# A change to a kernel

A Trainium2 kernel in Tile for eight cores. Each change is traced through the code before it is run; then its result is given, and at the end why.

## The inputs

From the reference program:

~~~python
kernel_name = 'mk_perceiver_d1_seqx_r4_9c0083'
~~~

The reference program's inputs, by name, type and shape, before any split over the cores:

~~~text
x: bfloat16 [2, 256, 256]
ctx_1024: bfloat16 [2, 4096, 256]
L0_xattn_w_q: bfloat16 [256, 1024]
L0_xattn_w_k: bfloat16 [256, 1024]
L0_xattn_w_v: bfloat16 [256, 1024]
L0_xattn_w_o: bfloat16 [1024, 256]
L0_attn_Wq: bfloat16 [256, 1024]
L0_attn_Wkv: bfloat16 [256, 2048]
L0_attn_Wo: bfloat16 [1024, 256]
L0_attn_pre_proj: bfloat16 [16, 16]
L0_attn_post_proj: bfloat16 [16, 16]
L0_attn_mem_k: bfloat16 [16, 16, 64]
L0_attn_mem_v: bfloat16 [16, 16, 64]
L0_ffn_w_gate: bfloat16 [768, 256]
L0_ffn_w_up: bfloat16 [768, 256]
L0_ffn_w_down: bfloat16 [256, 768]
~~~

## The kernel

This version passes the check below. Parts that the changes do not touch are left out, as marked.

~~~python
from concourse import bass, mybir
from concourse.libnrt import (
    PhysicalAddress,
    get_dma_mask_from_physical,
    logical_to_physical_core_id,
)
BF = mybir.dt.bfloat16
F32 = mybir.dt.float32
I16 = mybir.dt.int16
U16 = mybir.dt.uint16
ALU = mybir.AluOpType
ACTF = mybir.ActivationFunctionType
AX = mybir.AxisListType
POOL = mybir.EngineType.Pool
ALL8 = [list(range(8))]
QMAX = 32767.0
SAFE = 60.0
def input_shard_spec():
    grp = ("core_b", "hbm")
    all8 = ("core_a", "core_b", "hbm")
    return {
        "x": ("core_a", None, None),
        "ctx_1024": ("core_a", "hbm", None),
        "L0_xattn_w_q": (None, grp),
        "L0_xattn_w_k": (None, grp),
        "L0_xattn_w_v": (None, grp),
        "L0_ffn_w_gate": (all8, None),
        "L0_ffn_w_up": (all8, None),
        "L0_ffn_w_down": (all8, None),
    }
def _peers(arm):
    me = arm.logical % 8
    base = arm.logical - me
    out = []
    for r in range(8):
        phys = logical_to_physical_core_id(base + r, arm.node_id_4, trn_type="TRN2")
        out.append((r, phys, PhysicalAddress.from_phys(phys)))
    return me, int(arm) % 128, out
def _engine_sets(src, peers, wanted):
    legal = {r: get_dma_mask_from_physical(src, phys) for r, phys, _ in peers if r in wanted}
    far = [r for r in wanted if legal[r] != 0xFFFF]
# ... lines 42 to 55 left out
    return masks
def _transfer(mask, src, dst, pa, sem):
    return bass.RemoteDMATransfer(
        dma_engine_mask=mask,
        srcs=[src],
        dsts=[bass.Dst(dst, rid=pa.rid, pnc=pa.pnc, write_sem=sem)],
    )
def kernel(tc, ins, outs):
# ... lines 64 to 67 left out
    V, S, T, G, SP = nc.vector, nc.scalar, nc.tensor, nc.gpsimd, nc.sync
    r_v = V.partition_id() % 4
    r_sp = SP.partition_id() % 4
    with tc.sbuf_pool(name="main", bufs=1) as mp:
        ctxn = mp.tile([128, 16, 256], BF, name="ctxn")
        cv = ctx[0].rearrange("(p c) d -> p c d", c=16)
        xt = mp.tile([128, 2, 256], BF, name="xt")
        wq = mp.tile([128, 2, 256], BF, name="wq")
        wk = mp.tile([128, 2, 256], BF, name="wk")
        wv = mp.tile([128, 2, 256], BF, name="wv")
        SP.dma_start(out=xt[:], in_=x[0].rearrange("(c p) d -> p c d", p=128))
        S.dma_start(out=ctxn[:, 0:4, :], in_=cv[:, 0:4, :])
        SP.dma_start(out=wk[:], in_=ins["L0_xattn_w_k"][:, :].rearrange("(c p) n -> p c n", p=128))
        S.dma_start(out=ctxn[:, 4:8, :], in_=cv[:, 4:8, :])
# ... lines 82 to 85 left out
        wgu = mp.tile([96, 2, 256], BF, name="wgu")
        SP.dma_start(out=wgu[:, 0, :], in_=ins["L0_ffn_w_gate"][:, :])
        SP.dma_start(out=wgu[:, 1, :], in_=ins["L0_ffn_w_up"][:, :])
        wdn = mp.tile([32, 768], BF, name="wdn")
        SP.dma_start(out=wdn[:], in_=ins["L0_ffn_w_down"][:, :])
        idb = mp.tile([128, 128], BF, name="idb")
        G.memset(idb[:], 0.0)
        G.affine_select(out=idb[:], in_=idb[:], compare_op=ALU.not_equal, fill=1.0, base=0,
                        pattern=[[-1, 128]], channel_multiplier=1)
        mhalf = mp.tile([128, 2], F32, name="mhalf")
        G.memset(mhalf[:], -0.5)
        warm = mp.tile([128, 2], F32, name="warm")
        S.activation(warm[:], mhalf[:], ACTF.Exp)
        VA = mp.tile([128, 32, 4, 65], BF, name="VA")
        ctxT = mp.tile([128, 4, 2, 512], BF, name="ctxT")
        ctxR = [mp.tile([128, 2, 2, 512], BF, name=f"ctxR{h}") for h in range(2)]
        def layernorm(src, dst, tag):
            p, n = src[0].shape[0], len(src)
            st = mp.tile([p, n, 6], F32, name=f"st{tag}")
            mv = mp.tile([p, n, 2], F32, name=f"mv{tag}")
            ve = mp.tile([p, n], F32, name=f"ve{tag}")
            rs = mp.tile([p, n], F32, name=f"rs{tag}")
            for k in range(n):
                V.bn_stats(out=st[:, k, :], in_=src[k])
                V.bn_aggr(out=mv[:, k, :], in_=st[:, k, :])
            V.tensor_scalar(ve[:], mv[:, :, 1], 1e-5, None, ALU.add)
            G.tensor_tensor(rs[:], ve[:], mhalf[0:p, 0:n], ALU.pow)
            def apply(k):
                V.tensor_scalar(dst[k], src[k], mv[:, k, 0:1], rs[:, k : k + 1], ALU.subtract, ALU.mult)
            return apply
        KT = mp.tile([128, 2, 4096], BF, name="KT")
        qT = mp.tile([128, 2, 256], BF, name="qT")
        xn = mp.tile([128, 2, 256], BF, name="xn")
        xnT = mp.tile([128, 2, 256], BF, name="xnT")
        on = mp.tile([128, 2, 4, 64], BF, name="on")
        oT = [mp.tile([128, 2, 128], BF, name=f"oT{t}") for t in range(2)]
        wTg = mp.tile([128, 4, 96], BF, name="wTg")
        wTd = mp.tile([128, 6, 32], BF, name="wTd")
        oT_all = [mp.tile([128, 4, 2, 128], BF, name=f"oT_all{t}") for t in range(2)]
        wt_all_gu = mp.tile([128, 4, 8, 96], BF, name="wt_all_gu")
        wt_all_d = mp.tile([128, 8, 6, 32], BF, name="wt_all_d")
        mx_all = mp.tile([5, 8], F32, name="mx_all")
        yall = mp.tile([64, 8, 256], BF, name="yall")
        sg = mp.tile([96, 2, 8], F32, name="sg")
        rg = mp.tile([96, 2, 8], F32, name="rg")
        tg = mp.tile([96, 2, 8, 32], F32, name="tg")
        qg = mp.tile([96, 2, 8, 32], I16, name="qg")
        dg = mp.tile([96, 2, 8, 32], BF, name="dg")
        sd = mp.tile([32, 24], F32, name="sd")
        rd = mp.tile([32, 24], F32, name="rd")
        td = mp.tile([32, 24, 32], F32, name="td")
        qd = mp.tile([32, 24, 32], I16, name="qd")
        dd = mp.tile([32, 24, 32], BF, name="dd")
# ... lines 139 to 155 left out
        wo = mp.tile([128, 8, 256], BF, name="wo")
        aWq = mp.tile([128, 2, 1024], BF, name="aWq")
        aWkv = mp.tile([128, 2, 2048], BF, name="aWkv")
        aWo = mp.tile([128, 8, 256], BF, name="aWo")
        preE = mp.tile([128, 16], BF, name="preE")
        postE = mp.tile([128, 16], BF, name="postE")
        memk = mp.tile([16, 16, 64], BF, name="memk")
        memv = mp.tile([128, 16, 64], BF, name="memv")
        xown = mp.tile([64, 256], BF, name="xown")
        idf = mp.tile([128, 128], F32, name="idf")
        KT2 = mp.tile([128, 8, 272], BF, name="KT2")
        V2 = mp.tile([96, 3, 1024], BF, name="V2")
        xT2 = mp.tile([128, 2, 272], BF, name="xT2")
        Qbd = mp.tile([128, 8, 8, 4, 8], BF, name="Qbd")
        Pm = mp.tile([128, 8, 288], BF, name="Pm")
        m8 = mp.tile([128, 8], F32, name="m8")
        BDpre = mp.tile([128, 16, 8], BF, name="BDpre")
        BDpost = mp.tile([128, 16, 8], BF, name="BDpost")
        m8s = mp.tile([128, 8], F32, name="m8s")
        i4 = mp.tile([128, 8], F32, name="i4")
        c4 = mp.tile([128, 8], F32, name="c4")
        q4 = mp.tile([128, 1], F32, name="q4")
        tpos = mp.tile([128, 35], F32, name="tpos")
        cm = mp.tile([128, 35], BF, name="cm")
        cmask = mp.tile([128, 32], BF, name="cmask")
        gate = []
        late = mybir.DependencyInfo(mybir.DependencyClass.Sync, mybir.DependencyReason.DATA)
        def late_pool():
            G.memset(memv[:], 0.0)
            G.tensor_copy(idf[:], idb[:])
            G.memset(yall[:], 0.0)
            G.memset(xT2[:, :, 0:16], 0.0)
            G.memset(Qbd[:], 0.0)
            G.memset(Pm[:], 0.0)
            G.iota(i4[:], pattern=[[4, 8]], base=0, channel_multiplier=0, allow_small_or_imprecise_dtypes=True)
            G.iota(tpos[:], pattern=[[1, 35]], base=-3, channel_multiplier=0, allow_small_or_imprecise_dtypes=True)
        def late_dma(**kw):
            tc.add_manual_dep(SP.dma_start(**kw).ins, gate[3].ins.name, late, reason="behind the ctx exchange")
        def late_loads():
            late_dma(out=wo[:], in_=ins["L0_xattn_w_o"][:, :].rearrange("(c p) n -> p c n", p=128))
            late_dma(out=aWq[:], in_=ins["L0_attn_Wq"][:, :].rearrange("(c p) n -> p c n", p=128))
            late_dma(out=aWkv[:], in_=ins["L0_attn_Wkv"][:, :].rearrange("(c p) n -> p c n", p=128))
            late_dma(out=aWo[:], in_=ins["L0_attn_Wo"][:, :].rearrange("(c p) n -> p c n", p=128))
            pre, post = ins["L0_attn_pre_proj"], ins["L0_attn_post_proj"]
            for src, dst in ((pre, preE), (post, postE)):
                late_dma(out=dst[:], in_=src[:, :].unsqueeze(1).broadcast_to([16, 8, 16]))
            late_dma(out=memk[:], in_=ins["L0_attn_mem_k"][:, :, :].rearrange("h m d -> m h d"))
            late_dma(out=memv[0:16, :, :], in_=ins["L0_attn_mem_v"][:, :, :].rearrange("h m d -> m h d"))
            late_dma(
                out=xown[:],
                in_=x[0].rearrange("(i r) d -> r i d", r=4)[bass.ds(r_sp, 1), :, :].rearrange("o i d -> (o i) d"),
            )
        def late_constants(bank):
            V.tensor_reduce(m8[:], idf[:].rearrange("p (h i) -> p i h", i=8), AX.X, ALU.add)
            V.tensor_scalar(m8s[:], m8[:], 0.125, None, ALU.mult)
            m8sb = m8s[:].unsqueeze(1).broadcast_to([128, 16, 8])
            m8b = m8[:].unsqueeze(1).broadcast_to([128, 16, 8])
            G.tensor_tensor(BDpre[:], preE[:].unsqueeze(2).broadcast_to([128, 16, 8]), m8sb, ALU.mult)
            G.tensor_tensor(BDpost[:], postE[:].unsqueeze(2).broadcast_to([128, 16, 8]), m8b, ALU.mult)
            V.tensor_tensor(c4[:], i4[:], m8[:], ALU.mult)
            V.tensor_reduce(q4[:], c4[:], AX.X, ALU.add)
            V.tensor_scalar(cm[:], tpos[:], q4[:], -1e30, ALU.is_gt, ALU.mult)
            V.tensor_copy(cmask[:], cm[:, bass.ds(3 - r_v, 32)])
            mk = bank.tile([128, 8, 16], BF, name="pj", tag="pj")
            for c in range(8):
                T.transpose(mk[:, c, :], memk[:, 2 * c : 2 * c + 2, :], idb[0:16, 0:16])
            V.tensor_copy(KT2[:, :, 0:16], mk[:])
        with (
            tc.psum_pool(name="ps_sc", bufs=2) as psc,
            tc.psum_pool(name="ps_acc", bufs=1) as pacc,
            tc.psum_pool(name="ps_pj", bufs=2) as ppj,
            tc.sbuf_pool(name="ptp", bufs=4) as ptp,
        ):
            kmx = mp.tile([128, 2, 8], BF, name="kmx")
            kbd = mp.tile([128, 2, 2], BF, name="kbd")
            qabs = mp.tile([128, 2, 256], BF, name="qabs")
            okc = mp.tile([128, 1], F32, name="okc")
            okj = mp.tile([128, 8], F32, name="okj")
            one1 = mp.tile([128, 1], F32, name="one1")
            flag = mp.tile([1, 1], mybir.dt.int32, name="flag")
            def bound_keys():
                G.memset(kbd[:], 0.0)
                for hf in range(2):
                    sl = slice(64 * hf, 64 * hf + 64)
                    V.tensor_reduce(kbd[sl, :, hf], kmx[sl, :, :], AX.X, ALU.max, apply_absolute_value=True)
                S.activation(qabs[:], qT[:], ACTF.Abs)
            def bound_check():
                bd = ppj.tile([128, 8], F32, name="pj", tag="pj")
                for q in range(2):
                    for pr in range(2):
                        o = 4 * q + 2 * pr
                        T.matmul(bd[:, o : o + 2], lhsT=qabs[:, pr, 128 * q : 128 * q + 128], rhs=kbd[:, pr, :],
                                 start=True, stop=True, skip_group_check=True)
                V.tensor_scalar(okj[:], bd[:], 8.0 * SAFE, None, ALU.is_le, ALU.add, accum_out=okc[:])
            def bound_flag():
                tot = ppj.tile([1, 1], F32, name="pj", tag="pj")
                T.matmul(tot[:], lhsT=okc[:], rhs=one1[:], start=True, stop=True)
                V.tensor_scalar(flag[:], tot[:], 1023.5, None, ALU.is_lt)
            def exact_softmax():
                ks = mp.tile([128, 4096], BF, name="ks")
                vs = mp.tile([128, 32, 65], BF, name="vs")
                qs = mp.tile([128, 128], BF, name="qs")
                ax = mp.tile([128, 8, 65], F32, name="ax")
                mj = mp.tile([128, 4], F32, name="mj")
                nm = mp.tile([128, 1], F32, name="nm")
                hm = mp.tile([128, 2], F32, name="hm")
                G.memset(hm[:], 0.0)
                for hf in range(2):
                    G.memset(hm[64 * hf : 64 * hf + 64, hf : hf + 1], 1.0)
                def score_block(j):
                    sc = psc.tile([128, 1024], F32, name="sc", tag="sc")
                    for b in range(2):
                        T.matmul(sc[:, 512 * b : 512 * b + 512], lhsT=qs[:],
                                 rhs=ks[:, 1024 * j + 512 * b : 1024 * j + 512 * b + 512],
                                 start=True, stop=True, skip_group_check=True)
                    return sc
                with tc.For_i(0, 8) as i:
                    pr, pq = i // 4, i // 2
                    hf = i % 2
                    V.tensor_scalar(qs[:], qT[:].rearrange("p a (q n) -> p (a q) n", q=2)[:, bass.ds(pq, 1), :]
                                    .rearrange("p o n -> p (o n)"), hm[:, bass.ds(hf, 1)], None, ALU.mult)
                    V.tensor_copy(ks[:], KT[:, bass.ds(pr, 1), :].rearrange("p o n -> p (o n)"))
                    V.tensor_copy(vs[:], VA[:, :, bass.ds(pr * 2 + hf, 1), :].rearrange("p c o e -> p c (o e)"))
                    pa = ppj.tile([128, 65], F32, name="pj", tag="pj")
                    for j in range(4):
                        V.tensor_reduce(mj[:, j : j + 1], score_block(j)[:], AX.X, ALU.max)
                    V.tensor_reduce(nm[:], mj[:], AX.X, ALU.max)
                    V.tensor_scalar(nm[:], nm[:], -0.125, None, ALU.mult)
                    for j in range(4):
                        sc = score_block(j)
                        pe = ptp.tile([128, 1024], BF, name="pt", tag="pt")
                        S.activation(pe[:], sc[:], ACTF.Exp, bias=nm[:], scale=0.125)
                        tp = ppj.tile([128, 1024], BF, name="pj", tag="pj")
                        for c in range(8):
                            T.transpose(tp[:, 128 * c : 128 * c + 128], pe[:, 128 * c : 128 * c + 128], idb[:])
                        pt = ptp.tile([128, 1024], BF, name="pt", tag="pt")
                        V.tensor_copy(pt[:], tp[:])
                        for c in range(8):
                            T.matmul(pa[:], lhsT=pt[:, 128 * c : 128 * c + 128], rhs=vs[:, 8 * j + c, :],
                                     start=(j == 0 and c == 0), stop=(j == 3 and c == 7))
                    V.tensor_copy(ax[:, bass.ds(i, 1), :].rearrange("p o n -> p (o n)"), pa[:])
                for q in range(2):
                    for pr in range(2):
                        V.tensor_copy(acc[q][:, 2 * pr : 2 * pr + 2, :], ax[:, 4 * pr + 2 * q : 4 * pr + 2 * q + 2, :])
            def unit_src(u):
                h, o = u // 2, u % 2
                t = ctxT[:, h, :, :] if h < 4 else ctxR[(h - 4) // 2][:, h % 2, :, :]
                return lambda k, a, n: t[:, k, 256 * o + a : 256 * o + a + n]
            def k_proj(u, evac):
                src = unit_src(u)
                kp = ppj.tile([128, 2, 256], F32, name="pj", tag="pj")
                for pr in range(2):
                    for k in range(2):
                        T.matmul(kp[:, pr, :], lhsT=wk[:, k, 128 * pr : 128 * pr + 128], rhs=src(k, 0, 256),
                                 start=k == 0, stop=k == 1)
                gate.append(evac(KT[:, :, 256 * u : 256 * u + 256], kp[:]))
            def key_max(u):
                if u % 2:
                    V.tensor_reduce(kmx[:, :, u // 2], KT[:, :, 256 * u - 256 : 256 * u + 256], AX.X, ALU.max,
                                    apply_absolute_value=True)
            def v_proj(u, evac):
                src = unit_src(u)
                vp = ppj.tile([128, 2, 4, 64], F32, name="pj", tag="pj")
                for c in range(2):
                    for k in range(2):
                        T.matmul(vp[:, c, :, :], lhsT=src(k, 128 * c, 128), rhs=wv[:, k, :], start=k == 0, stop=k == 1)
                evac(VA[:, 2 * u : 2 * u + 2, :, 0:64], vp[:])
            acc = [pacc.tile([128, 4, 65], F32, name=f"acc{q}") for q in range(2)]
            pts = {}
            def scores(ch):
                sc = psc.tile([128, 2, 2, 256], F32, name="sc", tag="sc")
                for pr in range(2):
                    for hf in range(2):
                        T.matmul(sc[:, hf, pr, :],
                                 lhsT=KT[64 * hf : 64 * hf + 64, pr, 128 * ch : 128 * ch + 128],
                                 rhs=qT[64 * hf : 64 * hf + 64, pr, :], start=True, stop=True,
                                 skip_group_check=True)
                pt = ptp.tile([128, 2, 2, 256], BF, name="pt", tag="pt")
                S.activation(pt[:], sc[:], ACTF.Exp, scale=0.125)
                pts[ch] = pt
            def pv(ch, qs=(0, 1)):
                pt = pts[ch]
                for q in qs:
                    for pr in range(2):
                        for hf in range(2):
                            h = 2 * pr + hf
                            T.matmul(acc[q][:, h, :], lhsT=pt[:, hf, pr, 128 * q : 128 * q + 128], rhs=VA[:, ch, h, :],
                                     start=(ch == 0 and h == 0), stop=(ch == 31), skip_group_check=True)
            def ctx_transpose(h, tp):
                for c in range(4):
                    for k in range(2):
                        T.transpose(tp[:, k, 128 * c : 128 * c + 128],
                                    ctxn[:, 4 * h + c, 128 * k : 128 * k + 128], idb[:])
            sched = {mybir.EngineType.PE, mybir.EngineType.DVE, mybir.EngineType.Activation}
            with tc.manual_schedule(engines=sched):
                xn_apply = layernorm([xt[:, k, :] for k in range(2)], [xn[:, k, :] for k in range(2)], "x")
                tq = [psc.tile([128, 2, 2, 512], BF, name="sc", tag="sc") for _ in range(2)]
# ... lines 353 to 358 left out
                k_proj(0, V.tensor_copy)
                tp = ppj.tile([128, 2, 256], BF, name="pj", tag="pj")
# ... lines 361 to 366 left out
                qp = ppj.tile([128, 2, 256], F32, name="pj", tag="pj")
# ... lines 368 to 384 left out
            G.memset(VA[:, :, :, 64:65], 1.0)
            G.memset(one1[:], 1.0)
            late_pool()
            with tc.manual_schedule(engines=sched):
                for u in range(1, 2):
                    k_proj(u, V.tensor_copy)
                key_max(1)
                for u in range(16):
                    scores(2 * u)
                    scores(2 * u + 1)
                    if u + 2 < 16:
                        k_proj(u + 2, V.tensor_copy)
                    if u == 0:
                        v_proj(0, V.tensor_copy)
                    if u == 1:
                        late_loads()
                    if u > 0:
                        pv(2 * u - 1)
                    if u + 1 < 16:
                        v_proj(u + 1, S.copy if u % 2 else V.tensor_copy)
                    if u > 0 and deq:
                        deq.pop(0)()
                    if u + 2 < 16:
                        key_max(u + 2)
                    if u == 10:
                        tp = ppj.tile([128, 576], BF, name="pj", tag="pj")
# ... lines 411 to 419 left out
                    if u == 12:
                        late_constants(ppj)
                    if u == 13:
                        bound_keys()
                    if u == 14:
                        bound_check()
                    if u < 15:
                        pv(2 * u)
                bound_flag()
                for q in range(2):
                    pv(30, (q,))
                    pv(31, (q,))
# ... lines 432 to 434 left out
            with tc.manual_schedule(engines=sched):
                rden = mp.tile([128, 2, 4], F32, name="rden")
                for q in range(2):
                    V.reciprocal(rden[:, q, :], acc[q][:, :, 64])
                    V.tensor_tensor(on[:, q, :, :], acc[q][:, :, 0:64],
                                    rden[:, q, :].unsqueeze(2).broadcast_to([128, 4, 64]), ALU.mult)
                for q in range(2):
                    tp = ppj.tile([128, 2, 128], BF, name="pj", tag="pj")
                    for pr in range(2):
                        T.transpose(tp[:, pr, :], on[:, q, 2 * pr : 2 * pr + 2, :], idb[:])
                    (V.tensor_copy if q else S.copy)(oT[q][:], tp[:])
        with tc.collective(replica_groups=ALL8, shared_outs=[wt_all_gu[:], wt_all_d[:]], sems=1, stream="w") as cc:
            (rw,) = cc.sems
            inc = 0
# ... lines 449 to 468 left out
        with tc.psum_pool(name="ps_x2", bufs=1) as px2, tc.psum_pool(name="ps2", bufs=7) as p2:
            def bank(shape, dt=F32):
                return p2.tile(shape, dt, name="bk", tag="bk")
            oTo = mp.tile([128, 8, 64], BF, name="oTo")
            xTo = mp.tile([128, 2, 64], BF, name="xTo")
            x1n = mp.tile([128, 2, 256], BF, name="x1n")
            negm = mp.tile([128, 8], F32, name="negm")
            ssum = mp.tile([128, 8], F32, name="ssum")
            rsum = mp.tile([128, 8], F32, name="rsum")
            BDg = mp.tile([128, 8, 128], BF, name="BDg")
            AT = mp.tile([96, 3, 8, 128], BF, name="AT")
            oT2 = [mp.tile([128, 4, 64], BF, name=f"oT2{i}") for i in range(2)]
            x2p = px2.tile([64, 256], F32, name="x2p")
            def k_half(t, i, evac):
                kp = bank([128, 4, 128])
                for c4 in range(4):
                    for k in range(2):
                        c = 4 * i + c4
                        T.matmul(kp[:, c4, :], lhsT=aWkv[:, k, 128 * c : 128 * c + 128],
                                 rhs=xT2[:, k, 16 + 128 * t : 144 + 128 * t], start=k == 0, stop=k == 1)
                evac(KT2[:, 4 * i : 4 * i + 4, 16 + 128 * t : 144 + 128 * t], kp[:])
            def v_block(jc, n):
                m = (96, 96, 80)[jc]
                vp = bank([96, 512])
                if jc == 0:
                    T.matmul(vp[0:m, :], lhsT=idb[:, 0:96], rhs=memv[:, 8 * n : 8 * n + 8, :], start=True, stop=False)
                for k in range(2):
                    T.matmul(vp[0:m, :], lhsT=xT2[:, k, 96 * jc : 96 * jc + m],
                             rhs=aWkv[:, k, 1024 + 512 * n : 1024 + 512 * n + 512],
                             start=(k == 0 and jc > 0), stop=k == 1)
                return lambda evac: evac(V2[0:m, jc, 512 * n : 512 * n + 512], vp[0:m, :])
            def dots(groups):
# ... lines 501 to 511 left out
                ds_ = mp.tile([128, o], BF, name=f"ds{groups[0]}")
                return spans, dp, ds_
            xps = {}
            def mix(spans, ds_):
                xp = bank(ds_.shape)
                T.matmul(xp[:], lhsT=BDpre[:], rhs=ds_[:], start=True, stop=False, skip_group_check=True)
                for g, o, n in spans:
                    T.matmul(xp[:, o + n - 32 : o + n], lhsT=idb[:], rhs=cmask[:], start=False,
                             stop=True, skip_group_check=True)
                    xps[g] = xp[:, o : o + n]
            def rowmax(g):
                V.tensor_reduce(negm[:, g : g + 1], xps[g], AX.X, ALU.max, negate=True)
            def expo(g):
                S.activation(Pm[:, g, 0 : 48 + 32 * g], xps[g], ACTF.Exp, bias=negm[:, g : g + 1],
                             accum_out=ssum[:, g : g + 1])
            def rden2(g, eng):
                V.reciprocal(rsum[:, g : g + 2], ssum[:, g : g + 2])
                for k in (g + 1, g):
                    eng.tensor_scalar(BDg[:, k, :], BDpost[:].rearrange("p k i -> p (k i)"), rsum[:, k : k + 1], None,
                                      ALU.mult)
            def attn_t(j0, j1, g0, g1, evac):
                ap = bank([96, j1 - j0, g1 - g0, 128])
                for jc in range(j0, j1):
                    for g in range(g0, g1):
                        T.matmul(ap[:, jc - j0, g - g0, :], lhsT=Pm[:, g, 96 * jc : 96 * jc + 96],
                                 rhs=BDg[:, g, :], start=True, stop=True, skip_group_check=True)
                evac(AT[:, j0:j1, g0:g1, :], ap[:])
            with tc.manual_schedule(engines=sched):
# ... lines 540 to 635 left out
                for c in range(8):
                    T.matmul(x2p[:], lhsT=oT2[c // 4][:, c % 4, :], rhs=aWo[:, c, :], start=False, stop=c == 7)
            hf32 = mp.tile([64, 1, 256], F32, name="hf32")
            layernorm([x2p[:]], [hf32[:, 0, :]], "x2")(0)
            wdv = wt_all_d[:].rearrange("p r c e -> p c r e")
            hTp = bank([128, 128])
            for k in range(2):
                T.transpose(hTp[:, 64 * k : 64 * k + 64], hf32[:, 0, 128 * k : 128 * k + 128], idf[0:64, 0:64])
            def gate_up(hT):
                gu = []
                for t in range(2):
                    pp = bank([128, 384])
                    for c in range(6):
                        for k in range(2):
                            w = wt_all_gu[:, 2 * t + k, :, :].rearrange("p r e -> p (r e)")
                            T.matmul(pp[:, 64 * c : 64 * c + 64], lhsT=w[:, 128 * c : 128 * c + 128],
                                     rhs=hT[:, 64 * k : 64 * k + 64], start=k == 0, stop=k == 1)
                    gu.append(pp)
                return gu
            st5 = mp.tile([128, 5], F32, name="st5")
            hT0 = mp.tile([128, 128], BF, name="hT0")
            V.tensor_copy(hT0[:], hTp[:])
            V.tensor_reduce(st5[:, 0:1], hTp[:], AX.X, ALU.max, apply_absolute_value=True)
            g0p, u0p = gate_up(hT0)
            th0 = mp.tile([128, 384], F32, name="th0")
            ag = mp.tile([128, 384], F32, name="ag")
            au = mp.tile([128, 384], F32, name="au")
            sl0 = mp.tile([128, 384], F32, name="sl0")
            pr0 = mp.tile([128, 384], F32, name="pr0")
            S.activation(th0[:], g0p[:], ACTF.Tanh, scale=0.5)
            S.activation(ag[:], g0p[:], ACTF.Abs)
            S.activation(au[:], u0p[:], ACTF.Abs)
# ... lines 668 to 673 left out
            mp5 = bank([5, 128])
            T.transpose(mp5[:], st5[:], idf[:])
            m5 = mp.tile([5, 1], F32, name="m5")
            V.tensor_reduce(m5[:], mp5[:], AX.X, ALU.max)
            with tc.collective(replica_groups=ALL8, shared_outs=[mx_all[:]], sems=1, stream="m") as cc:
                (rm,) = cc.sems
# ... lines 680 to 686 left out
            gm = mp.tile([5, 1], F32, name="gm")
            V.tensor_reduce(gm[:], mx_all[:], AX.X, ALU.max)
            bp = bank([128, 5])
            T.matmul(bp[:], lhsT=gm[:].broadcast_to([5, 128]), rhs=idf[0:5, 0:5], start=True, stop=True)
            sv = mp.tile([128, 5], F32, name="sv")
            iv = mp.tile([128, 5], F32, name="iv")
            V.tensor_scalar(sv[:, 0:3], bp[:, 0:3], 1.0 / QMAX, 1e-12, ALU.mult, ALU.max)
            V.tensor_scalar(sv[:, 3:5], bp[:, 3:5], 0.5 / QMAX, 1e-12, ALU.mult, ALU.max)
            V.reciprocal(iv[:], sv[:])
            s_h, s_u, s_g, s_2, s_o = (sv[:, k : k + 1] for k in range(5))
            i_h, i_u, i_g, i_2, i_o = (iv[:, k : k + 1] for k in range(5))
            hi = mp.tile([128, 128], I16, name="hi")
            V.tensor_scalar(hi[:], hTp[:], i_h, None, ALU.mult)
            hT1 = mp.tile([128, 128], BF, name="hT1")
            V.tensor_scalar(hT1[:], hi[:], s_h, None, ALU.mult)
            k4 = mp.tile([128, 3], F32, name="k4")
# ... lines 703 to 706 left out
            gi = mp.tile([128, 384], I16, name="gi")
            th1 = mp.tile([128, 384], F32, name="th1")
            su = mp.tile([128, 384], U16, name="su")
            ui = mp.tile([128, 384], I16, name="ui")
            g2 = mp.tile([128, 384], I16, name="g2")
            oi = mp.tile([128, 384], I16, name="oi")
            ob = mp.tile([128, 384], BF, name="ob")
# ... lines 714 to 726 left out
            x2s = mp.tile([64, 256], F32, name="x2s")
            S.copy(x2s[:], x2p[:])
            ysb = mp.tile([64, 256], BF, name="ysb")
# ... lines 730 to 742 left out
~~~

## The check

Each version is built for the chip and then run in the instruction-level simulator with its race detector on. The run must end, and the outputs must be finite and agree with the reference within bounds. A version can fail by a data race, a semaphore race, a deadlock, NaN or inf, wrong values, a read of memory that it has not written, or a refusal by the build. The simulator fills memory that was never written with NaN and refuses most reads of bytes that still belong to an earlier tile. Tile gives a tile its slot at its first write; tiles of one tag take their slots in the order in which the code first writes them, while other ready work may be reordered; a deadlock over slots is found when the kernel is built.

## Change 1, to the kernel above

~~~diff
--- before.py
+++ after.py
@@ -14,6 +14,7 @@
 POOL = mybir.EngineType.Pool
 ALL8 = [list(range(8))]
 QMAX = 32767.0
+DIRECT = (4, 5, 12, 13, 14, 15)
 SAFE = 60.0
 def input_shard_spec():
     grp = ("core_b", "hbm")
@@ -94,9 +95,13 @@
                         pattern=[[-1, 128]], channel_multiplier=1)
         mhalf = mp.tile([128, 2], F32, name="mhalf")
         G.memset(mhalf[:], -0.5)
+        pid4 = mp.tile([128, 4], F32, name="pid4")
+        pid1 = mp.tile([128, 1], F32, name="pid1")
+        G.memset(pid4[:], 0.0)
+        V.tensor_copy(pid1[:], pid4[:, bass.ds(r_v, 1)])
         warm = mp.tile([128, 2], F32, name="warm")
         S.activation(warm[:], mhalf[:], ACTF.Exp)
-        VA = mp.tile([128, 32, 4, 65], BF, name="VA")
+        VA = mp.tile([128, 32, 4, 64], BF, name="VA")
         ctxT = mp.tile([128, 4, 2, 512], BF, name="ctxT")
         ctxR = [mp.tile([128, 2, 2, 512], BF, name=f"ctxR{h}") for h in range(2)]
         def layernorm(src, dst, tag):
@@ -117,7 +122,6 @@
         qT = mp.tile([128, 2, 256], BF, name="qT")
         xn = mp.tile([128, 2, 256], BF, name="xn")
         xnT = mp.tile([128, 2, 256], BF, name="xnT")
-        on = mp.tile([128, 2, 4, 64], BF, name="on")
         oT = [mp.tile([128, 2, 128], BF, name=f"oT{t}") for t in range(2)]
         wTg = mp.tile([128, 4, 96], BF, name="wTg")
         wTd = mp.tile([128, 6, 32], BF, name="wTd")
@@ -224,27 +228,29 @@
             tc.psum_pool(name="ps_sc", bufs=2) as psc,
             tc.psum_pool(name="ps_acc", bufs=1) as pacc,
             tc.psum_pool(name="ps_pj", bufs=2) as ppj,
-            tc.sbuf_pool(name="ptp", bufs=4) as ptp,
+            tc.sbuf_pool(name="ptp", bufs=6) as ptp,
+            tc.sbuf_pool(name="psum", bufs=3) as psum_,
         ):
-            kmx = mp.tile([128, 2, 8], BF, name="kmx")
-            kbd = mp.tile([128, 2, 2], BF, name="kbd")
+            kmx = mp.tile([128, 24], F32, name="kmx")
+            kjunk = mp.tile([128, 2, 512], BF, name="kjunk")
+            kbd = mp.tile([128, 2], BF, name="kbd")
             qabs = mp.tile([128, 2, 256], BF, name="qabs")
             okc = mp.tile([128, 1], F32, name="okc")
             okj = mp.tile([128, 8], F32, name="okj")
             one1 = mp.tile([128, 1], F32, name="one1")
+            ones64 = mp.tile([128, 64], BF, name="ones64")
             flag = mp.tile([1, 1], mybir.dt.int32, name="flag")
             def bound_keys():
                 G.memset(kbd[:], 0.0)
                 for hf in range(2):
                     sl = slice(64 * hf, 64 * hf + 64)
-                    V.tensor_reduce(kbd[sl, :, hf], kmx[sl, :, :], AX.X, ALU.max, apply_absolute_value=True)
-                S.activation(qabs[:], qT[:], ACTF.Abs)
+                    V.tensor_reduce(kbd[sl, hf : hf + 1], kmx[sl, :], AX.X, ALU.max, apply_absolute_value=True)
             def bound_check():
                 bd = ppj.tile([128, 8], F32, name="pj", tag="pj")
                 for q in range(2):
                     for pr in range(2):
                         o = 4 * q + 2 * pr
-                        T.matmul(bd[:, o : o + 2], lhsT=qabs[:, pr, 128 * q : 128 * q + 128], rhs=kbd[:, pr, :],
+                        T.matmul(bd[:, o : o + 2], lhsT=qabs[:, pr, 128 * q : 128 * q + 128], rhs=kbd[:],
                                  start=True, stop=True, skip_group_check=True)
                 V.tensor_scalar(okj[:], bd[:], 8.0 * SAFE, None, ALU.is_le, ALU.add, accum_out=okc[:])
             def bound_flag():
@@ -259,6 +265,10 @@
                 mj = mp.tile([128, 4], F32, name="mj")
                 nm = mp.tile([128, 1], F32, name="nm")
                 hm = mp.tile([128, 2], F32, name="hm")
+                rx = mp.tile([128, 8], F32, name="rx")
+                xx = mp.tile([128, 8, 64], F32, name="xx")
+                V.memset(vs[:, :, 64:65], 1.0)
+                V.memset(den[:], 1.0)
                 G.memset(hm[:], 0.0)
                 for hf in range(2):
                     G.memset(hm[64 * hf : 64 * hf + 64, hf : hf + 1], 1.0)
@@ -275,7 +285,7 @@
                     V.tensor_scalar(qs[:], qT[:].rearrange("p a (q n) -> p (a q) n", q=2)[:, bass.ds(pq, 1), :]
                                     .rearrange("p o n -> p (o n)"), hm[:, bass.ds(hf, 1)], None, ALU.mult)
                     V.tensor_copy(ks[:], KT[:, bass.ds(pr, 1), :].rearrange("p o n -> p (o n)"))
-                    V.tensor_copy(vs[:], VA[:, :, bass.ds(pr * 2 + hf, 1), :].rearrange("p c o e -> p c (o e)"))
+                    V.tensor_copy(vs[:, :, 0:64], VA[:, :, bass.ds(pr * 2 + hf, 1), :].rearrange("p c o e -> p c (o e)"))
                     pa = ppj.tile([128, 65], F32, name="pj", tag="pj")
                     for j in range(4):
                         V.tensor_reduce(mj[:, j : j + 1], score_block(j)[:], AX.X, ALU.max)
@@ -294,33 +304,38 @@
                             T.matmul(pa[:], lhsT=pt[:, 128 * c : 128 * c + 128], rhs=vs[:, 8 * j + c, :],
                                      start=(j == 0 and c == 0), stop=(j == 3 and c == 7))
                     V.tensor_copy(ax[:, bass.ds(i, 1), :].rearrange("p o n -> p (o n)"), pa[:])
+                V.reciprocal(rx[:], ax[:, :, 64])
+                V.tensor_tensor(xx[:], ax[:, :, 0:64], rx[:].unsqueeze(2).broadcast_to([128, 8, 64]), ALU.mult)
                 for q in range(2):
                     for pr in range(2):
-                        V.tensor_copy(acc[q][:, 2 * pr : 2 * pr + 2, :], ax[:, 4 * pr + 2 * q : 4 * pr + 2 * q + 2, :])
+                        T.transpose(accT[:, pr, 128 * q : 128 * q + 128], xx[:, 4 * pr + 2 * q : 4 * pr + 2 * q + 2, :],
+                                    idf[:])
             def unit_src(u):
                 h, o = u // 2, u % 2
                 t = ctxT[:, h, :, :] if h < 4 else ctxR[(h - 4) // 2][:, h % 2, :, :]
                 return lambda k, a, n: t[:, k, 256 * o + a : 256 * o + a + n]
-            def k_proj(u, evac):
+            def k_proj(u):
                 src = unit_src(u)
                 kp = ppj.tile([128, 2, 256], F32, name="pj", tag="pj")
                 for pr in range(2):
                     for k in range(2):
                         T.matmul(kp[:, pr, :], lhsT=wk[:, k, 128 * pr : 128 * pr + 128], rhs=src(k, 0, 256),
                                  start=k == 0, stop=k == 1)
-                gate.append(evac(KT[:, :, 256 * u : 256 * u + 256], kp[:]))
-            def key_max(u):
+                gate.append(V.tensor_scalar(KT[:, :, 256 * u : 256 * u + 256], kp[:], 1.0, None, ALU.mult, ALU.max,
+                                            accum_out=kmx[:, u : u + 1]))
+            def key_min(u):
                 if u % 2:
-                    V.tensor_reduce(kmx[:, :, u // 2], KT[:, :, 256 * u - 256 : 256 * u + 256], AX.X, ALU.max,
-                                    apply_absolute_value=True)
+                    V.tensor_scalar(kjunk[:], KT[:, :, 256 * u - 256 : 256 * u + 256], 1.0, None, ALU.mult, ALU.min,
+                                    accum_out=kmx[:, 16 + u // 2 : 17 + u // 2])
             def v_proj(u, evac):
                 src = unit_src(u)
                 vp = ppj.tile([128, 2, 4, 64], F32, name="pj", tag="pj")
                 for c in range(2):
                     for k in range(2):
                         T.matmul(vp[:, c, :, :], lhsT=src(k, 128 * c, 128), rhs=wv[:, k, :], start=k == 0, stop=k == 1)
-                evac(VA[:, 2 * u : 2 * u + 2, :, 0:64], vp[:])
-            acc = [pacc.tile([128, 4, 65], F32, name=f"acc{q}") for q in range(2)]
+                evac(VA[:, 2 * u : 2 * u + 2, :, :], vp[:])
+            accT = pacc.tile([128, 2, 256], F32, name="accT")
+            den = pacc.tile([128, 2, 256], F32, name="den")
             pts = {}
             def scores(ch):
                 sc = psc.tile([128, 2, 2, 256], F32, name="sc", tag="sc")
@@ -333,14 +348,24 @@
                 pt = ptp.tile([128, 2, 2, 256], BF, name="pt", tag="pt")
                 S.activation(pt[:], sc[:], ACTF.Exp, scale=0.125)
                 pts[ch] = pt
-            def pv(ch, qs=(0, 1)):
+            def pv(ch):
                 pt = pts[ch]
-                for q in qs:
-                    for pr in range(2):
-                        for hf in range(2):
-                            h = 2 * pr + hf
-                            T.matmul(acc[q][:, h, :], lhsT=pt[:, hf, pr, 128 * q : 128 * q + 128], rhs=VA[:, ch, h, :],
-                                     start=(ch == 0 and h == 0), stop=(ch == 31), skip_group_check=True)
+                for pr in range(2):
+                    for hf in range(2):
+                        T.matmul(accT[64 * hf : 64 * hf + 64, pr, :], lhsT=VA[:, ch, 2 * pr + hf, :],
+                                 rhs=pt[:, hf, pr, :], start=(ch == 0 and pr == 0), stop=(ch == 31),
+                                 skip_group_check=True)
+            sums, dens = {}, []
+            def presum(u, eng):
+                sums[u] = psum_.tile([128, 2, 2, 256], BF, name="sm", tag="sm")
+                eng.tensor_tensor(sums[u][:], pts[2 * u][:], pts[2 * u + 1][:], ALU.add)
+            def row_sums(u, last=False):
+                for src in [sums[u]] if u in sums else [pts[2 * u], pts[2 * u + 1]]:
+                    end = last and src is not pts[2 * u]
+                    for hf in range(2):
+                        T.matmul(den[64 * hf : 64 * hf + 64, :, :], lhsT=ones64[:], rhs=src[:, hf, :, :],
+                                 start=not dens, stop=end, skip_group_check=True)
+                    dens.append(u)
             def ctx_transpose(h, tp):
                 for c in range(4):
                     for k in range(2):
@@ -356,7 +381,7 @@
                 S.copy(ctxT[:, 1, :, :], tq[0][:, 1, :, :])
                 xn_apply(0)
                 xn_apply(1)
-                k_proj(0, V.tensor_copy)
+                k_proj(0)
                 tp = ppj.tile([128, 2, 256], BF, name="pj", tag="pj")
                 for t in range(2):
                     for k in range(2):
@@ -382,30 +407,37 @@
                             _transfer(mask, ctxT[:, 2 * h : 2 * h + 2, :, :], ctxR[h][:], pa, cc.sems[h].sem)])
                 for h in range(2):
                     cc.wait_inc(cc.sems[h], 16, acquire=[ctxR[h][:]])
-            G.memset(VA[:, :, :, 64:65], 1.0)
+            G.memset(ones64[:], 1.0)
             G.memset(one1[:], 1.0)
             late_pool()
             with tc.manual_schedule(engines=sched):
-                for u in range(1, 2):
-                    k_proj(u, V.tensor_copy)
-                key_max(1)
+                k_proj(1)
+                key_min(1)
                 for u in range(16):
                     scores(2 * u)
+                    if u >= 13:
+                        pv(2 * u - 2)
                     scores(2 * u + 1)
                     if u + 2 < 16:
-                        k_proj(u + 2, V.tensor_copy)
-                    if u == 0:
-                        v_proj(0, V.tensor_copy)
+                        k_proj(u + 2)
                     if u == 1:
                         late_loads()
+                        S.activation(qabs[:], qT[:], ACTF.Abs)
+                    v_proj(u, S.copy if u % 2 and u < 8 else V.tensor_copy)
+                    if u + 2 < 16:
+                        key_min(u + 2)
+                    if u not in DIRECT:
+                        presum(u, G)
                     if u > 0:
+                        if u < 13:
+                            pv(2 * u - 2)
                         pv(2 * u - 1)
-                    if u + 1 < 16:
-                        v_proj(u + 1, S.copy if u % 2 else V.tensor_copy)
+                        if u - 1 in DIRECT:
+                            row_sums(u - 1)
+                    if u > 1 and u - 2 not in DIRECT:
+                        row_sums(u - 2)
                     if u > 0 and deq:
                         deq.pop(0)()
-                    if u + 2 < 16:
-                        key_max(u + 2)
                     if u == 10:
                         tp = ppj.tile([128, 576], BF, name="pj", tag="pj")
                         for t in range(2):
@@ -419,30 +451,23 @@
                         V.tensor_copy(wTd[:], tp[:, 384:576].rearrange("p (t e) -> p t e", e=32))
                     if u == 12:
                         late_constants(ppj)
-                    if u == 13:
+                    if u == 14:
                         bound_keys()
-                    if u == 14:
+                    if u == 15:
                         bound_check()
-                    if u < 15:
-                        pv(2 * u)
                 bound_flag()
-                for q in range(2):
-                    pv(30, (q,))
-                    pv(31, (q,))
+                pv(30)
+                pv(31)
+                row_sums(15, last=True)
             unsafe = nc.values_load(flag[0:1, 0:1], min_val=0, max_val=1)
             with tc.If(unsafe > 0):
                 exact_softmax()
             with tc.manual_schedule(engines=sched):
-                rden = mp.tile([128, 2, 4], F32, name="rden")
-                for q in range(2):
-                    V.reciprocal(rden[:, q, :], acc[q][:, :, 64])
-                    V.tensor_tensor(on[:, q, :, :], acc[q][:, :, 0:64],
-                                    rden[:, q, :].unsqueeze(2).broadcast_to([128, 4, 64]), ALU.mult)
-                for q in range(2):
-                    tp = ppj.tile([128, 2, 128], BF, name="pj", tag="pj")
-                    for pr in range(2):
-                        T.transpose(tp[:, pr, :], on[:, q, 2 * pr : 2 * pr + 2, :], idb[:])
-                    (V.tensor_copy if q else S.copy)(oT[q][:], tp[:])
+                rden = mp.tile([128, 2, 2, 128], F32, name="rden")
+                for t in range(2):
+                    ts = slice(128 * t, 128 * t + 128)
+                    V.reciprocal(rden[:, t, :, :], den[:, :, ts])
+                    V.tensor_tensor(oT[t][:], accT[:, :, ts], rden[:, t, :, :], ALU.mult)
         with tc.collective(replica_groups=ALL8, shared_outs=[wt_all_gu[:], wt_all_d[:]], sems=1, stream="w") as cc:
             (rw,) = cc.sems
             inc = 0
@@ -466,7 +491,8 @@
                         for r, _, pa in peers if r in mine])
             for t in range(2):
                 cc.wait_inc(cc.sems[t], 16, acquire=[oT_all[t][:]])
-        with tc.psum_pool(name="ps_x2", bufs=1) as px2, tc.psum_pool(name="ps2", bufs=7) as p2:
+        with tc.psum_pool(name="ps_x2", bufs=1) as px2, tc.psum_pool(name="ps2", bufs=7) as p2, \
+                tc.sbuf_pool(name="s3", bufs=1) as s3:
             def bank(shape, dt=F32):
                 return p2.tile(shape, dt, name="bk", tag="bk")
             oTo = mp.tile([128, 8, 64], BF, name="oTo")
@@ -635,7 +661,7 @@
                     (V.tensor_copy if i else S.copy)(oT2[i][:], op[:].rearrange("p c g i -> p c (g i)"))
                 for c in range(8):
                     T.matmul(x2p[:], lhsT=oT2[c // 4][:, c % 4, :], rhs=aWo[:, c, :], start=False, stop=c == 7)
-            hf32 = mp.tile([64, 1, 256], F32, name="hf32")
+            hf32 = s3.tile([64, 1, 256], F32, name="hf32")
             layernorm([x2p[:]], [hf32[:, 0, :]], "x2")(0)
             wdv = wt_all_d[:].rearrange("p r c e -> p c r e")
             hTp = bank([128, 128])
@@ -652,16 +678,16 @@
                                      rhs=hT[:, 64 * k : 64 * k + 64], start=k == 0, stop=k == 1)
                     gu.append(pp)
                 return gu
-            st5 = mp.tile([128, 5], F32, name="st5")
-            hT0 = mp.tile([128, 128], BF, name="hT0")
+            st5 = s3.tile([128, 5], F32, name="st5")
+            hT0 = s3.tile([128, 128], BF, name="hT0")
             V.tensor_copy(hT0[:], hTp[:])
             V.tensor_reduce(st5[:, 0:1], hTp[:], AX.X, ALU.max, apply_absolute_value=True)
             g0p, u0p = gate_up(hT0)
-            th0 = mp.tile([128, 384], F32, name="th0")
-            ag = mp.tile([128, 384], F32, name="ag")
-            au = mp.tile([128, 384], F32, name="au")
-            sl0 = mp.tile([128, 384], F32, name="sl0")
-            pr0 = mp.tile([128, 384], F32, name="pr0")
+            th0 = s3.tile([128, 384], F32, name="th0")
+            ag = s3.tile([128, 384], F32, name="ag")
+            au = s3.tile([128, 384], F32, name="au")
+            sl0 = s3.tile([128, 384], F32, name="sl0")
+            pr0 = s3.tile([128, 384], F32, name="pr0")
             S.activation(th0[:], g0p[:], ACTF.Tanh, scale=0.5)
             S.activation(ag[:], g0p[:], ACTF.Abs)
             S.activation(au[:], u0p[:], ACTF.Abs)
@@ -673,7 +699,7 @@
             V.tensor_reduce(st5[:, 3:4], sl0[:], AX.X, ALU.max)
             mp5 = bank([5, 128])
             T.transpose(mp5[:], st5[:], idf[:])
-            m5 = mp.tile([5, 1], F32, name="m5")
+            m5 = s3.tile([5, 1], F32, name="m5")
             V.tensor_reduce(m5[:], mp5[:], AX.X, ALU.max)
             with tc.collective(replica_groups=ALL8, shared_outs=[mx_all[:]], sems=1, stream="m") as cc:
                 (rm,) = cc.sems
@@ -684,33 +710,33 @@
                     cc.remote_dma_fused([
                         _transfer(one[r], m5[:], mx_all[:, me : me + 1], pa, rm.sem) for r, _, pa in peers])
                 cc.wait_inc(rm, 8, acquire=[mx_all[:]])
-            gm = mp.tile([5, 1], F32, name="gm")
+            gm = s3.tile([5, 1], F32, name="gm")
             V.tensor_reduce(gm[:], mx_all[:], AX.X, ALU.max)
             bp = bank([128, 5])
             T.matmul(bp[:], lhsT=gm[:].broadcast_to([5, 128]), rhs=idf[0:5, 0:5], start=True, stop=True)
-            sv = mp.tile([128, 5], F32, name="sv")
-            iv = mp.tile([128, 5], F32, name="iv")
+            sv = s3.tile([128, 5], F32, name="sv")
+            iv = s3.tile([128, 5], F32, name="iv")
             V.tensor_scalar(sv[:, 0:3], bp[:, 0:3], 1.0 / QMAX, 1e-12, ALU.mult, ALU.max)
             V.tensor_scalar(sv[:, 3:5], bp[:, 3:5], 0.5 / QMAX, 1e-12, ALU.mult, ALU.max)
             V.reciprocal(iv[:], sv[:])
             s_h, s_u, s_g, s_2, s_o = (sv[:, k : k + 1] for k in range(5))
             i_h, i_u, i_g, i_2, i_o = (iv[:, k : k + 1] for k in range(5))
-            hi = mp.tile([128, 128], I16, name="hi")
+            hi = s3.tile([128, 128], I16, name="hi")
             V.tensor_scalar(hi[:], hTp[:], i_h, None, ALU.mult)
-            hT1 = mp.tile([128, 128], BF, name="hT1")
+            hT1 = s3.tile([128, 128], BF, name="hT1")
             V.tensor_scalar(hT1[:], hi[:], s_h, None, ALU.mult)
-            k4 = mp.tile([128, 3], F32, name="k4")
+            k4 = s3.tile([128, 3], F32, name="k4")
             V.tensor_scalar(k4[:, 0:1], s_g, 0.5, None, ALU.mult)
             V.tensor_scalar(k4[:, 1:2], s_g, i_2, 1.0 / 65536.0, ALU.mult, ALU.mult)
             V.tensor_scalar(k4[:, 2:3], s_2, s_u, i_o, ALU.mult, ALU.mult)
             g1p, u1p = gate_up(hT1)
-            gi = mp.tile([128, 384], I16, name="gi")
-            th1 = mp.tile([128, 384], F32, name="th1")
-            su = mp.tile([128, 384], U16, name="su")
-            ui = mp.tile([128, 384], I16, name="ui")
-            g2 = mp.tile([128, 384], I16, name="g2")
-            oi = mp.tile([128, 384], I16, name="oi")
-            ob = mp.tile([128, 384], BF, name="ob")
+            gi = s3.tile([128, 384], I16, name="gi")
+            th1 = s3.tile([128, 384], F32, name="th1")
+            su = s3.tile([128, 384], U16, name="su")
+            ui = s3.tile([128, 384], I16, name="ui")
+            g2 = s3.tile([128, 384], I16, name="g2")
+            oi = s3.tile([128, 384], I16, name="oi")
+            ob = s3.tile([128, 384], BF, name="ob")
             hs = [slice(0, 192), slice(192, 384)]
             for a in hs:
                 V.tensor_scalar(gi[:, a], g1p[:, a], i_g, None, ALU.mult)
@@ -724,9 +750,9 @@
             fp = bank([64, 8, 32])
             for c in range(6):
                 T.matmul(fp[:], lhsT=ob[:, 64 * c : 64 * c + 64], rhs=wdv[:, c, :, :], start=c == 0, stop=c == 5)
-            x2s = mp.tile([64, 256], F32, name="x2s")
+            x2s = s3.tile([64, 256], F32, name="x2s")
             S.copy(x2s[:], x2p[:])
-            ysb = mp.tile([64, 256], BF, name="ysb")
+            ysb = s3.tile([64, 256], BF, name="ysb")
             V.scalar_tensor_tensor(ysb[:], fp[:].rearrange("p r e -> p (r e)"), s_o[0:64, :], x2s[:], ALU.mult, ALU.add)
             with tc.collective(replica_groups=ALL8, shared_outs=[yall[:]], sems=1, stream="y") as cc:
                 (ry,) = cc.sems
~~~

### Trace

1. The hunks in order.
   - `DIRECT` is a tuple of units.
   - `pid4`/`pid1` add a memset and a register-offset copy; `VA` narrows to 64 columns; `on` goes.
   - `ptp` goes from 4 to 6 slots; the new SBUF pool `psum_` has 3 slots, tag "sm".
   - `kmx` becomes [128,24] F32; `kjunk` and `ones64` are new; `kbd` is [128,2].
   - `bound_keys`/`bound_check` follow the new shapes.
   - `exact_softmax` gets `rx`, `xx`, a memset of `den` and transposes into `accT`.
   - `k_proj` evacuates with an accumulator output; `key_min` replaces `key_max`.
   - `accT` and `den` replace `acc`; `pv` is rewritten, and `presum` and `row_sums` are new.
   - The unit loop is reordered, and the epilogue writes `oT` directly.
   - The tail tiles move from `mp` to a new pool `s3`.

2. `pid1` copies `pid4[:, bass.ds(r_v, 1)]`, with r_v in 0..3 and width 4. The memset covers all four columns and nothing reads `pid1`. In bounds.

3. PSUM banks. `sc` is 1024 fp32, two banks, times two slots: 4. `pj` takes 2. `accT` and `den` are 2×256×4 = 2048 bytes, one bank each. The total is 8, and the two removed `acc` tiles also held one bank each.

4. Does the `start` flag in `pv` destroy a partial sum? At ch=0 the order is (pr0,hf0), (pr0,hf1), (pr1,hf0), (pr1,hf1). The first starts with output partitions 0-63, the second with 64-127. The Trainium skill's PSUM page gives the cleared region as the bank times the written quadrants, so the second start leaves quadrants 0 and 1 alone. Both pr1 products find clear bits in columns 256-511 and overwrite. At ch=1 no start is set and all four add. `stop` falls at ch=31 for every region. The sums survive.

5. `den`: `start=not dens`, and `dens.append(u)` stands after the hf loop, so both halves of the first source start, in separate quadrants. The first call is `row_sums(0)` at u=2. Each output is 64 partitions by 512 columns, the largest one bank takes. In the last call u=15 is in `DIRECT`, the sources are `pts[30]` and `pts[31]`, and `end` is true only for 31.

6. Is every chunk counted once? `pv`: u=1 gives 0 and 1; u=12 gives 22 and 23; u=13 gives 24 before `scores(27)` and 25 later; u=15 gives 28 and 29; the tail gives 30 and 31. `row_sums`: summed units 0-3 and 6-11 run at u=2..5 and 8..13; direct units 4, 5, 12, 13, 14 run at u=5, 6, 13, 14, 15; unit 15 runs in the tail. That makes 16 units, each once.

7. Who writes `VA` before `pv`? `v_proj(u)` at trip u writes chunks 2u and 2u+1, all 64 columns. `pv(2u-2)` at trip u reads what trip u-1 wrote. At u=13 the early `pv(24)` reads the output of `v_proj(12)`. With 64 columns, the removed ones memset leaves no unwritten byte.

8. Can slots deadlock? `pt` of chunk 2u takes the slot of chunk 2u-6, unit u-3, whose `pv`, `presum` and direct sums are all written by trip u-2. For "sm", `presum(3)` needs the slot of `sums[0]`, read by `row_sums(0)` at u=2. `presum(8)` takes that of `sums[3]` (order 0,1,2,3,6,7,8), read at u=5. PE waits on GpSimd only for `presum(u-2)`, which needs exps of trip u-2 and a slot freed by trip u-3. No wait points forward.

9. Tag "pj": per trip `kp`, then `vp`, each evacuated before the next one of its slot. ScalarE evacuates `vp` at u=1,3,5,7 after two exps whose scores PE has already issued. At u=14 no `k_proj` is made; at u=15 come `vp` and `bd`, then `tot` after the loop, all in one order on PE and VectorE. No cycle forms.

10. `gate[3]`: entries come from `k_proj` 0, 1, 2 (u=0) and 3 (u=1), and `late_loads()` at u=1 follows `k_proj(3)`. The index exists.

11. The `kmx` columns: `k_proj` fills 0..15, and `key_min` at odd 1..15 fills 16..23. `bound_keys` runs at u=14; `k_proj(15)` and `key_min(15)` run at u=13. All 24 are written. The accumulator form uses op1 as the reduction, the shape `okj` already has with ALU.add. Suppose the accumulator started at 0 for max or min: would the bound break? The largest magnitude of the max and min set is unchanged by an extra 0, so no. Merging both head pairs only loosens the bound; at worst the exact branch runs.

12. `qabs` is written on ScalarE at u=1 from `qT` and read at u=15. `kbd` has a full memset, then two quarter writes. `bd` has four two-column products, each with its own start; none accumulates, so clearing bits harms nothing.

13. The exact branch, if taken: `xx` index 4pr+2q+hf equals i, since pr=i//4 and pq=i//2=2pr+q. The transpose puts hf*64+e on partitions, as `accT` has it. fp32 input, `idf` fp32 and fp32 output agree. `vs` column 64 is memset before the loop. `den` is set to 1 by VectorE in fp32, a legal PSUM write.

14. Epilogue: `oT[t]` is [128,2,128], partition 64hf+e, then pr, then query. Before, the transpose of `on[:, q, 2pr:2pr+2]` gave the same layout. `rden[:, t]` is [128,2,128] from `den[:, :, ts]`. The product has one PSUM input, `accT`; `rden` is in SBUF.

15. `presum` runs on GpSimd with SBUF operands only. The bf16 rounding of pair sums enters only the denominator, relative about 2^-9 per term and averaged over 4096 keys. Small against bf16 outputs.

16. Space: the full total is not formed here, but the difference can be. In 32-byte padded sizes, `mp` gains 32+32+64+2048+128+32+2048+2016 = 6400 and loses 256+1024, so +5120. The two pools add 4096+6144 = 10240. The tiles sent to `s3` take 17344 out of `mp`. The attention phase holds 1984 bytes less than before; in the tail `s3` follows closed pools.

17. Does `s3` reuse live bytes? `ptp` and `psum_` close before it opens and Tile orders the reuse behind their readers. Remote destinations `mx_all` and `yall` stay in `mp`; only sources `m5` and `ysb` move. Each `s3` tile keeps its writer before its reader.

18. No fault was found. The riskiest access is `pv` with two starts into one `accT` bank; the quadrant-wise clear, together with the pr0 product coming before the pr1 product in each half, closes it. Next is the max/min accumulator output, whose legality rests on the form already used for `okj`. The forecast is a pass.

Verdict before the run: it passes the check (chance of passing: 83 in 100).

### Result

The version passed the check.

## Why change 1 passed

A near version was refused by the build:

~~~text
AssertionError: tensor_tensor: in0 and in1 cannot both be in PSUM; an instruction reads at most one non-scalar input from PSUM (copy one to SBUF first)
~~~

From that version to this one (the hunks that bear on the fault; 7 others are left out):

~~~diff
--- before.py
+++ after.py
@@ -464,7 +464,9 @@
                 exact_softmax()
             with tc.manual_schedule(engines=sched):
+                rden = mp.tile([128, 2, 2, 128], F32, name="rden")
                 for t in range(2):
                     ts = slice(128 * t, 128 * t + 128)
-                    V.tensor_tensor(oT[t][:], accT[:, :, ts], den[:, :, ts], ALU.divide)
+                    V.reciprocal(rden[:, t, :, :], den[:, :, ts])
+                    V.tensor_tensor(oT[t][:], accT[:, :, ts], rden[:, t, :, :], ALU.mult)
         with tc.collective(replica_groups=ALL8, shared_outs=[wt_all_gu[:], wt_all_d[:]], sems=1, stream="w") as cc:
             (rw,) = cc.sems
~~~

The easiest place to break was the new epilogue. The old code normalised from `acc[q]` with `rden` in SBUF; now numerator `accT` and denominator `den` both come from `pacc`, so both lie in PSUM. The near version divided them in one instruction, `V.tensor_tensor(oT[t][:], accT[:, :, ts], den[:, :, ts], ALU.divide)`. The build's message, "in0 and in1 cannot both be in PSUM", fits that line, the only two-tensor VectorE instruction that the printed hunk removes.

The passing version puts `V.reciprocal(rden[:, t, :, :], den[:, :, ts])` first, which reads one PSUM tensor and writes SBUF. The product then reads `accT` from PSUM and `rden` from SBUF.

The deciding rule is in the message, and the Trainium skill's PSUM page agrees: a VectorE instruction takes at most one tensor input from PSUM, and given two, trn2 reads the second as zeros without an error. The refusal therefore guards against a real fault on the chip (not run there).

The other sharp place is the two starts in `pv`. At chunk 0 only `pr == 0` starts, once for partitions 0-63 and once for 64-127. Each clears the written bits of its own two quadrants, so the `pr == 1` columns overwrite first and add from chunk 1 on.

The trace in hindsight. Step 14 decided it: "The product has one PSUM input, `accT`; `rden` is in SBUF." That is the very property the near version lacked. Steps 4 and 6 hold on recount: ten summed units and six direct ones make 16.

Step 8 is false in "PE waits on GpSimd only for `presum(u-2)`". The `den` products also read `ones64`, `bound_check` reads `kbd` and `bound_flag` reads `one1`, all of which have a `G.memset`. Those memsets are issued earlier than the products, so its finding of no cycle stands. Step 9 is incomplete in "per trip `kp`, then `vp`": tag "pj" is also taken by `tp` at u=10 and `mk` at u=12; the build found no slot deadlock with them.

The accumulator form with max and min in steps 11 and 18 rested on the likeness to `okj`; the pass settles that the build accepts it. Step 16 compared sizes without the full total; the pass settles that it fits.

To carry over. When a change moves a second operand of a VectorE `tensor_tensor` into PSUM, check that the other tensor input lies in SBUF; here the reciprocal into `rden` is what makes the product legal.
